# A change to a kernel

A Trainium2 kernel in raw Bass. Each change is traced through the code before it is run; then its result is given, and at the end why.

## The inputs

From the reference program:

~~~python
kernel_name = 'mk_seq_preln_d1_jaxref_r8_6383b8'
~~~

The reference program's inputs, by name, type and shape:

~~~text
L0_attn_x: float32 [8, 512, 128]
L0_attn_Wq: float32 [128, 128]
L0_attn_bq: float32 [128]
L0_attn_Wk: float32 [128, 128]
L0_attn_bk: float32 [128]
L0_attn_Wv: float32 [128, 128]
L0_attn_bv: float32 [128]
L0_attn_q_scale: float32 [8]
L0_attn_q_bias: float32 [8]
L0_attn_k_scale: float32 [8]
L0_attn_k_bias: float32 [8]
L0_attn_v_scale: float32 [8]
L0_attn_v_bias: float32 [8]
L0_attn_Wo: float32 [128, 128]
L0_attn_bo: float32 [128]
L0_ffn_w_gate: int32 [384, 128]
L0_ffn_w_up: int32 [384, 128]
L0_ffn_w_down: int32 [128, 384]
~~~

## The kernel

This version passes the check below. Parts that the changes do not touch are left out, as marked.

~~~python
import numpy as np
import concourse.bass as bass
from concourse import mybir
from contextlib import ExitStack
F32 = mybir.dt.float32
F16 = mybir.dt.float16
I32 = mybir.dt.int32
ALU = mybir.AluOpType
ACT = mybir.ActivationFunctionType
AX = mybir.AxisListType
B, S, D = 8, 512, 128
NH, HD = 16, 8
HID = 384
P = 128
NT = S // P
NF = HID // P
NG = 4
NU = NG * NT
STRIP = 32
HC = HD + 1
NO = 2
SLOTS = 4
SHIFT_SLOT = SLOTS - 1
SHIFT_UNITS = (2.0 ** 15, 2.0 ** 5, 1.0)
SHIFTS = len(SHIFT_UNITS)
LN_EPS, HEAD_EPS = 1e-5, 1e-6
# ... lines 27 to 38 stand in the diff
        7: ["b_x2T"], 8: ["b_g0"], 9: ["b_u0"], 10: ["c_OT0", "b_g1"], 11: ["b_u1"],
# ... lines 40 to 53 stand in the diff
    def same_bank(p):
        return BANK[p] == BANK[piece]
# ... lines 56 to 72 left out
def wait_apart(eng, sem, value, passed):
    at_least(eng, sem, value)
    eng.sem_inc(passed, 1)
def build(nc, x_d, Wq_d, bq_d, Wk_d, bk_d, Wv_d, bv_d, qs_d, qb_d, ks_d, kb_d, vs_d, vb_d, Wo_d, bo_d,
          wg_d, wu_d, wd_d, parts_d, out_d):
    ctx = ExitStack()
    with ctx:
        def sb(name, shape, dt=F32):
            return ctx.enter_context(nc.sbuf_tensor(name, shape, dt))
        def ps(name, shape, dt=F32):
            return ctx.enter_context(nc.psum_tensor(name, shape, dt))
        def sem(name):
            return ctx.enter_context(nc.semaphore(name))
        ident = sb("ident", [P, P])
        wraw = sb("wraw", [P, 6, D])
        head_sum = sb("head_sum", [P, 6 * NH])
        wqkv = sb("wqkv", [P, 6, D])
        affine = sb("affine", [P, 6])
        q_aff = sb("q_aff", [P, 2])
# ... lines 92 to 96 left out
        wg_i = sb("wg_i", [P, NF, D], I32)
        wu_i = sb("wu_i", [P, NF, D], I32)
        wd_i = sb("wd_i", [P, NF, D], I32)
        wg_f = sb("wg_f", [P, NF, D])
        wu_f = sb("wu_f", [P, NF, D])
        wd_f = sb("wd_f", [P, NF, D])
# ... lines 103 to 105 left out
        neg_half = sb("neg_half", [P, NT])
        prm = sb("prm", [P, 4, HD])
# ... lines 108 to 127 stand in the diff
        shift_pick = sb("shift_pick", [P, HD])
# ... lines 129 to 134 stand in the diff
        rs1 = sb("rs1", [P, NT])
        xn = sb("xn", [P, NT, D])
        xnT = sb("xnT", [P, S])
# ... lines 138 to 143 left out
        hv = sb("hv", [P, 3, NT, NH])
        hy = sb("hy", [P, 3, NT, NH])
# ... lines 146 to 148 left out
        parts = sb("parts", [P, 2, 2, S], F16)
        qst = sb("qst", [P, NG, S], F16)
        kst = sb("kst", [P, NG, S], F16)
        vaug = sb("vaug", [P, NT, NH, STRIP])
# ... lines 153 to 155 left out
        on = sb("on", [P, NT, D])
# ... lines 157 to 172 left out
        y = sb("y", [P, NT, D])
        scores = ps("scores", [P, 4, S])
# ... lines 175 to 182 stand in the diff
        parts_stored = sem("parts_stored")
        stackA_loaded = sem("stackA_loaded")
# ... lines 185 to 188 left out
        passed = sem("passed")
        filled = sem("filled")
# ... lines 191 to 196 stand in the diff
        bo2_done = sem("bo2_done")
        wT_filled = sem("wT_filled")
        wT_copied = sem("wT_copied")
        bound_step = sem("bound_step")
        flag_ready = sem("flag_ready")
        shift_step = sem("shift_step")
        shift_filled = sem("shift_filled")
        shift_stored = sem("shift_stored")
# ... lines 205 to 210 stand in the diff
        rs1_done = sem("rs1_done")
        xn_done = sem("xn_done")
        xT_filled = sem("xT_filled")
        xnT_done = sem("xnT_done")
# ... lines 215 to 223 left out
        hv_done = sem("hv_done")
        hv_v_done = sem("hv_v_done")
        seed_done = sem("seed_done")
        newton = sem("newton")
        rsqrt_done = sem("rsqrt_done")
# ... lines 229 to 231 left out
        part_done = sem("part_done")
# ... lines 233 to 269 left out
        read_out.update({f"g{j}": (ga_done, NF, j) for j in range(NF)})
        read_out.update({f"u{j}": (h_done, NF, j) for j in range(NF)})
# ... lines 272 to 278 stand in the diff
        x2Ts = [side[:, 2, :], oacc[:, :]]
        last_gates = [scores[:, j, :] for j in range(NF)]
        last_ups = [scores[:, 3, :], side[:, 0, :], side[:, 1, :]]
        last_downs = [oacc[:, 0:D], side[:, 2, 0:D], scores[:, 0, 0:D], scores[:, 1, 0:D]]
# ... lines 283 to 294 stand in the diff
                    wait_apart(sp, stackB_loaded, 16 * STACK_DMAS * b, passed)
                for part, places in enumerate(PLACES):
                    wait_apart(sp, part_done, 2 * b + part + 1, passed)
                    for which, slot, step, n in places:
                        src = parts[:, part:part + 1, which, :]
# ... lines 300 to 305 stand in the diff
                for which, stack in ((0, qst), (1, kst)):
                    src = parts_d[which].rearrange("(c q) r s -> (q r) c s", c=NG)
                    sp.dma_start(stack[:, 2 * half:2 * half + 2, :], src[:, 2 * half:2 * half + 2, :])\
                      .then_inc(loaded, 16)
            def load_res(b):
                wait_apart(sp, xbo_done, b, passed)
                sp.dma_start(x_res[:, :, :], x_t[b, :, :, :]).then_inc(xres_loaded, 16)
            def store_out(b):
                wait_apart(sp, y_done, b + 1, passed)
                sp.dma_start(out_t[b, :, :, :], y[:, :, :]).then_inc(out_stored, 16)
            def shift_rows(i):
                sp.wait_ge(mx_part_done, SHIFTS * (i + 1))
# ... lines 318 to 321 left out
                sp.wait_ge(maxes_stored, 16 * NH * (i + 1))
                sp.dma_start(qst[:, :, :], parts_d[0].rearrange("(c q) r s -> (q r) c s", c=NG)).then_inc(shift_loaded, 16)
                sp.wait_ge(shift_loaded, 16 * (i + 1))
# ... lines 325 to 343 stand in the diff
            load_res(0)
# ... lines 345 to 353 stand in the diff
            def turn(i, phase):
                load_stack(i, 1, stackB_loaded)
# ... lines 356 to 378 left out
        def _(pool):
# ... lines 380 to 395 left out
            def residual(b):
                pool.wait_ge(xres_loaded, 16 * (b + 1))
                at_least(pool, x2_done, b)
                pool.tensor_tensor(out=x_bo[:, :, :], in0=x_res[:, :, :],
# ... lines 400 to 411 stand in the diff
                    .then_inc(shift_step, 1)
                pool.wait_ge(shift_step, 1)
# ... lines 414 to 426 left out
                pool.wait_ge(shift_step, 8)
                pool.tensor_tensor(out=shift_col[:, 0:1], in0=shift_col[:, 0:1], in1=shift_col[:, 2:3], op=ALU.add)\
# ... lines 429 to 437 stand in the diff
                if "a" in PHASES[phase]:
                    v_squares(i + 1)
                if "b" in PHASES[phase]:
# ... lines 441 to 446 stand in the diff
            turn(B - 2, "near")
            turn(B - 1, "last")
# ... lines 449 to 452 left out
        def _(act):
            for k, src in enumerate((Wq_d, Wk_d, Wv_d)):
# ... lines 455 to 464 stand in the diff
            def copy_o(b, o):
                act.wait_ge(pv_done, NU * b + NU // NO * (o + 1))
                at_least(act, OT_filled, NO * b + o)
                act.activation(osb[:, :], oacc[:, :], ACT.Copy).then_inc(osb_done, 1)
# ... lines 469 to 488 stand in the diff
                    kt = u % NT
                    at_least(act, pv_done, NU * i + u - NT + 1)
                    for c in range(2):
                        act.wait_ge(qk_done, 2 * NU * i + 2 * u + c + 1)
                        act.activation(probs[:, kt, 2 * c:2 * c + 2, :], scores[:, 2 * c:2 * c + 2, :], ACT.Exp,
                                       scale=unscale[:, 0:1].bitcast(F32)).then_inc(exp_done, 1)
                        if c == 0 and u == NU // NO + 1:
# ... lines 496 to 502 stand in the diff
                        tanh(i - 1, j, side[:, BANK[f"b_g{j}"], :])
            turn(0, "first")
# ... lines 505 to 509 left out
            act.wait_ge(pv_done, NU * B)
# ... lines 511 to 516 left out
        def _(pe):
            pe.wait_ge(filled, 3)
            for _ in range(WARM_UP):
                pe.matmul(scores[:, 3, 0:P], ident[:, :], ident[:, :], start=True, stop=True)
            def prepare_later_weights():
                for m, w in enumerate((wg_f, wu_f, wd_f)):
                    pe.wait_ge(ints_floated, m + 1)
# ... lines 524 to 530 stand in the diff
                    done, per_sequence, place = read_out[p[2:]]
                    at_least(pe, done, per_sequence * b + place + 1)
                return side[:, BANK[piece], :]
            def transposes(dst, src, tiles=range(NT)):
                for k, t in enumerate(tiles):
                    last = pe.transpose(dst[:, k * P:(k + 1) * P], src(t), ident[:, :])
                return last
            def strips(out, weights, moving, start=True, stop=True):
                for c in range(NG):
                    cols = slice(STRIP * c, STRIP * (c + 1))
                    last = pe.matmul(out[cols, :], weights[:, cols], moving, start=start, stop=stop)
# ... lines 542 to 607 left out
            def row_max_scores(i):
# ... lines 609 to 616 left out
                wait_apart(pe, mx_taken, NH * NT * (i + 1), passed)
                pe.transpose(scores[0:NH * NT, 0, 0:P], mx[:, :, :], ident[:, :]).then_inc(mxT_filled, 1)
                pe.wait_ge(shift_loaded, 16 * (i + 1))
# ... lines 620 to 642 stand in the diff
                        piece(name, i, [] if name in SECOND_HALVES else occupants_before(phase, i, name))
                    if u >= 1 or phase != "first":
# ... lines 645 to 683 left out
            for j in range(NF):
                pe.wait_ge(h_done, NF * (B - 1) + j + 1)
                for t in range(NT):
                    down = pe.matmul(last_downs[t], hT[:, j, t * P:(t + 1) * P], wdT[:, j, :],
                                     start=(j == 0), stop=(j == NF - 1))
                    if j == NF - 1:
# ... lines 690 to 709 stand in the diff
                dve.wait_ge(bo2_filled, 1)
                dve.tensor_tensor(out=bo2_row[:, :], in0=scores[:, 3, 0:D], in1=bo_row[:, :], op=ALU.add)\
                   .then_inc(bo2_done, 1)
            def score_bound():
                steps = [0]
                def link(ins):
                    steps[0] += 1
                    ins.then_inc(bound_step, 1)
                    dve.wait_ge(bound_step, steps[0])
                dve.wait_ge(prm_loaded, 64)
# ... lines 720 to 722 left out
                link(dve.scalar_tensor_tensor(out=bnd[:, 4:6], in0=bnd[:, 0:2], scalar=float(HD), in1=bnd[:, 2:4],
                                              op0=ALU.mult, op1=ALU.add))
# ... lines 725 to 757 stand in the diff
                    dve.bn_stats(stats[:, t, :], src[:, t, :]).then_inc(stats_done, 1)
                for t in tiles:
                    wait_apart(dve, stats_done, NT * b + t + 1, passed)
                    dve.bn_aggr(mv[:, t, :], stats[:, t, :]).then_inc(mv_done, 1)
            def norm_apply(b, src, dst, mv, rs, rs_done, done, half=None):
                tiles, n = (range(NT), 0) if half is None else (half_tiles[half], half)
                dve.wait_ge(rs_done, b + 1 + n)
# ... lines 765 to 774 stand in the diff
                   .then_inc(xnT_done, 1)
            def centred(b, w):
                name, sem_f = (("e_q", q_filled), ("e_k", k_filled))[w]
                dve.wait_ge(sem_f, b + 1)
                dve.tensor_tensor(out=qk_c[:, w, :, :],
                                  in0=side[:, BANK[name], :].rearrange("p (t d) -> p t d", t=NT),
                                  in1=wqkv[:, 3 + w, :].unsqueeze(1).broadcast_to((P, NT, D)), op=ALU.add)\
                   .then_inc(qkc_done, 1)
            def centred_v(b):
                dve.wait_ge(v_filled, b + 1)
                at_least(dve, vaugB_done, b)
                dve.tensor_tensor(out=v_c[:, :, :],
                                  in0=side[:, BANK["a_v"], :].rearrange("p (t d) -> p t d", t=NT),
                                  in1=wqkv[:, 5, :].unsqueeze(1).broadcast_to((P, NT, D)), op=ALU.add)\
                   .then_inc(vc_done, 1)
            def sums_v(b):
                dve.wait_ge(vsq_done, b + 1)
                dve.reduce_sum(v_sum[:, :], v_sq[:, :, :].rearrange("p t (h d) -> p (t h) d", d=HD), AX.X)\
                   .then_inc(vsum_done, 1)
                dve.wait_ge(vsum_done, b + 1)
                dve.tensor_scalar(hv[:, 2, :, :].rearrange("p t h -> p (t h)"), v_sum[:, :], 1.0 / HD, HEAD_EPS,
                                  ALU.mult, ALU.add).then_inc(hv_v_done, 1)
            def sums_qk(b):
                dve.wait_ge(qksq_done, 2 * (b + 1))
                dve.reduce_sum(qk_sum[:, :], qk_sq[:, :, :, :].rearrange("p w t (h d) -> p (w t h) d", d=HD), AX.X)\
                   .then_inc(qksum_done, 1)
# ... lines 801 to 832 stand in the diff
                                      in1=hy[:, w, :, :].rearrange("p t h -> p (t h)").unsqueeze(2)
                                      .broadcast_to((P, NT * NH, HD)), op=ALU.mult).then_inc(qkn_done, 1)
            def affined(b, w):
                name = ("a_rq", "a_rk")[w]
                dve.wait_ge(r_filled, 2 * b + w + 1)
                sc, bi = ((q_aff[:, 0:1], q_aff[:, 1:2]), (k_aff[:, 0:1], k_aff[:, 1:2]))[w]
                dve.tensor_scalar(qk_f[:, w, :], side[:, BANK[name], :], sc, bi, ALU.mult, ALU.add).then_inc(qkf_done, 1)
            def first_part(b):
                at_least(dve, parts_stored, 16 * PART_DMAS * b)
                dve.wait_ge(qkf_done, 2 * (b + 1))
                dve.tensor_copy(parts[:, 0, :, :], qk_f[:, :, :]).then_inc(part_done, 1)
            def second_part(b):
                dve.wait_ge(part_done, 2 * b + 1)
                dve.tensor_tensor(out=parts[:, 1, :, :], in0=qk_f[:, :, :], in1=parts[:, 0, :, :], op=ALU.subtract)\
                   .then_inc(part_done, 1)
# ... lines 848 to 854 stand in the diff
                    last = dve.tensor_tensor(out=vaug[:, :, hs, HC * k:HC * k + HD], in0=v,
                                             in1=hy[:, 2, :, hs].unsqueeze(3).broadcast_to((P, NT, NG, HD)),
                                             op=ALU.mult)
                last.then_inc(vaugA_done if half == 0 else vaugB_done, 1)
            def divide(b, half):
# ... lines 860 to 864 left out
                for k in range(2):
                    last = dve.reciprocal(rinv[:, k, :, :], o[:, :, :, HC * k + HD])
# ... lines 867 to 909 left out
            def row_maxima(i):
# ... lines 911 to 918 left out
                dve.tensor_scalar(mx_parts[:, 0, :], top, 1.0 / SHIFT_UNITS[0], None, ALU.mult).then_inc(mx_part_done, 1)
                dve.wait_ge(mx_part_done, n + 1)
                dve.scalar_tensor_tensor(out=mx_rest[:, :], in0=mx_parts[:, 0, :], scalar=-SHIFT_UNITS[0], in1=top,
                                         op0=ALU.mult, op1=ALU.add).then_inc(mx_rest_done, 1)
# ... lines 923 to 925 left out
                dve.wait_ge(mx_part_done, n + 2)
# ... lines 927 to 969 stand in the diff
                    fill_v(i, 1)
# ... lines 971 to 997 left out
                if behind:
# ... lines 999 to 1013 stand in the diff
                    silu_up(i - 1, 2)
# ... lines 1015 to 1080 left out
    parts = nc.dram_tensor("parts_dram", (2, P, SLOTS, S), F16, kind="Internal").ap()
# ... lines 1082 to 1085 left out
~~~

## The check

Each version is built for the chip and then run in the instruction-level simulator with its race detector on. The run must end, and the outputs must be finite and agree with the reference within bounds. A version can fail by a data race, a semaphore race, a deadlock, NaN or inf, wrong values, a read of memory that it has not written, or a refusal by the build. The simulator fills memory that was never written with NaN and refuses most reads of bytes that still belong to an earlier tile. The race detector takes semaphore waits and drains, with what follows from them, as order. Queue order serves between TensorE's matmuls and transposes, except in the row-tile case below; on another engine it does not order a compute instruction's write after an earlier compute instruction's read, whatever the distance. It also counts as data races, when nothing orders them, two engines on one PSUM bank and 32-partition quadrant, reads included; two matmuls from different row tiles of one tiling mode into one bank and quadrant; and two Pool instructions in which different Q7 cores both read or both write the same 16 partitions, the cores being counted from each operand's start partition. A wait on an engine's compute instruction covers its earlier compute instructions. Most reads of SBUF or PSUM bytes last written under another tensor's name are refused, padding included.

## Change 1, to the kernel above

~~~diff
--- before.py
+++ after.py
@@ -27,12 +27,11 @@
 W_SCALE = float(np.float32(1.0 / 127.0))
 SCORE_BOUND = 60.0
 RSQRT_SEED = float(0x5F3759DF)
-EXPONENT = 0x7F800000
 UNIT = float(1 << 23)
 BIAS = 127
 TOP = 12
 PLACES = [[(0, 0, 1, 2), (1, 0, 2, 2)], [(0, 2, 1, 1), (1, 1, 1, 1)]]
-WARM_UP = 10
+WARM_UP = 18
 STACK_DMAS = 2
 PART_DMAS = sum(len(p) for p in PLACES)
 SIDE = {0: ["a_v"], 1: ["a_rq"], 2: ["b_OT1", "a_rk"], 3: ["b_onT", "e_xT"], 4: ["b_Wo"], 5: ["e_q"], 6: ["e_k"],
@@ -40,14 +39,18 @@
         12: ["b_g2"], 13: ["b_u2"], 14: ["b_d0"], 15: ["b_d1"]}
 BANK = {"a_v": 1, "a_rq": 2, "b_OT1": 0, "a_rk": 1, "b_onT": 2, "e_xT": 0, "b_Wo": 1, "e_q": 2, "e_k": 0, "b_x2T": 1,
         "b_g0": 2, "b_u0": 0, "c_OT0": 2, "b_g1": 1, "b_u1": 0, "b_g2": 1, "b_u2": 2, "b_d0": 0}
+FIRST_SIDE = {1: ["f_xT"], 2: ["f_q"], 3: ["f_k"], 4: ["a_v"], 6: ["e_xT"], 8: ["a_rq"], 9: ["a_rk", "e_q"], 10: ["e_k"],
+              11: ["c_OT0"]}
+BANK.update({"f_xT": 0, "f_q": 2, "f_k": 0})
 SECOND_HALVES = {"b_d1": "b_d0"}
-SIDE_ORDER = [p for u in range(NU) for p in SIDE.get(u, []) if p not in SECOND_HALVES]
-PHASES = {"first": "ace", "loop": "abce", "near": "abc", "last": "bc"}
-TURNS_AHEAD = {"e": 2, "a": 1, "c": 0, "b": -1}
-PROLOGUE = [("e_xT", -2), ("a_v", -1), ("e_q", -2), ("e_k", -2), ("a_rq", -1), ("a_rk", -1),
-            ("e_xT", -1), ("e_q", -1), ("e_k", -1)]
+PHASES = {"first": "face", "loop": "abce", "near": "abc", "last": "bc"}
+TURNS_AHEAD = {"e": 2, "f": 1, "a": 1, "c": 0, "b": -1}
+PROLOGUE = [("e_xT", -2), ("e_q", -2), ("e_k", -2), ("a_v", -1), ("a_rq", -1), ("a_rk", -1)]
+def slots_of(phase):
+    return FIRST_SIDE if phase == "first" else SIDE
 def pieces_of(phase):
-    return [p for p in SIDE_ORDER if p[0] in PHASES[phase]]
+    return [p for u in range(NU) for p in slots_of(phase).get(u, [])
+            if p[0] in PHASES[phase] and p not in SECOND_HALVES]
 def sequence_of(piece, i):
     return i + TURNS_AHEAD[piece[0]]
 def occupants_before(phase, i, piece):
@@ -108,20 +111,21 @@
         prm2 = sb("prm2", [P, 4, HD])
         bnd = sb("bnd", [P, 8])
         flag = sb("flag", [P, 1], I32)
+        prm_sq = sb("prm_sq", [P, 4, HD])
         size = sb("size", [P, 2, HD])
-        expo = sb("expo", [P, 2, HD], I32)
+        expo = sb("expo", [P, 2, HD])
         expo_sum = sb("expo_sum", [P, HD])
-        expo_top = sb("expo_top", [P, 1])
-        top_half = sb("top_half", [P, 1])
-        joint_raw = sb("joint_raw", [P, 1], I32)
+        expo_top = sb("expo_top", [P, 4])
         joint = sb("joint", [P, 1], I32)
         unscale = sb("unscale", [P, 1], I32)
         aff2 = sb("aff2", [P, 4])
         aff_size = sb("aff_size", [P, 2])
-        aff_expo = sb("aff_expo", [P, 2], I32)
+        aff_expo = sb("aff_expo", [P, 2])
         expo_gap = sb("expo_gap", [P, 1])
         joint_half = sb("joint_half", [P, 1])
-        factor_raw = sb("factor_raw", [P, 1], I32)
+        expo_fit = sb("expo_fit", [P, 1])
+        q_expo = sb("q_expo", [P, 1], I32)
+        k_expo = sb("k_expo", [P, 3])
         factors = sb("factors", [P, 2], I32)
         k_aff = sb("k_aff", [P, 2])
         shift_four = sb("shift_four", [P, NH // 2, HD])
@@ -129,6 +133,7 @@
         shift_col = sb("shift_col", [P, 3])
         shift_fill = sb("shift_fill", [P, 2, S], F16)
         x_in = sb("x_in", [P, NT, D])
+        x_in1 = sb("x_in1", [P, NT, D])
         stats1 = sb("stats1", [P, NT, 6])
         mv1 = sb("mv1", [P, NT, 2])
         ve1 = sb("ve1", [P, NT])
@@ -175,8 +180,12 @@
         oacc = ps("oacc", [P, S])
         side = ps("side", [P, 3, S])
         w_loaded = sem("w_loaded")
+        b_loaded = sem("b_loaded")
+        group_loaded = sem("group_loaded")
+        x1_loaded = sem("x1_loaded")
         prm_loaded = sem("prm_loaded")
         wi_loaded = sem("wi_loaded")
+        qk_aff_loaded = sem("qk_aff_loaded")
         aux_loaded = sem("aux_loaded")
         x_loaded = sem("x_loaded")
         xres_loaded = sem("xres_loaded")
@@ -191,6 +200,7 @@
         consts = sem("consts")
         head_sums_done = sem("head_sums_done")
         w_centred = sem("w_centred")
+        squares_own = sem("squares_own")
         small_done = sem("small_done")
         ints_floated = sem("ints_floated")
         bo2_filled = sem("bo2_filled")
@@ -205,6 +215,7 @@
         shift_cleared = sem("shift_cleared")
         size_step = sem("size_step")
         unscale_done = sem("unscale_done")
+        qk_aff_done = sem("qk_aff_done")
         stats1_done = sem("stats1_done")
         mv1_done = sem("mv1_done")
         ve1_done = sem("ve1_done")
@@ -272,7 +283,7 @@
         x_t = x_d.rearrange("b (p t) d -> b p t d", t=NT)
         out_t = out_d.rearrange("b (p t) d -> b p t d", t=NT)
         head_vec = [qs_d, qb_d, ks_d, kb_d, vs_d, vb_d]
-        N_W, N_AUX = 3 + 3, 6 + 2
+        N_W, N_QK_AFF, N_AUX = 3, 4, 2 + 2
         OTs = [side[:, 1, :], side[:, 0, :]]
         onTs = [scores[:, 1, :], scores[:, 2, :]]
         Wos = [scores[:, 0, :], scores[:, 3, :]]
@@ -283,12 +294,25 @@
         HALF_TILES = NT // 2
         half_cols = [slice(0, S // 2), slice(S // 2, S)]
         half_tiles = [range(0, HALF_TILES), range(HALF_TILES, NT)]
+        def store_own_parts(eng, which):
+            for part, places in enumerate(PLACES):
+                eng.wait_ge(part_done, part + 1)
+                for w, slot, step, n in places:
+                    if w == which:
+                        src = parts[:, part:part + 1, which, :]
+                        eng.dma_start(parts_d[which, :, slot:slot + step * (n - 1) + 1:step, :],
+                                      src if n == 1 else src.broadcast_to((P, n, S))).then_inc(parts_stored, 16)
+        def load_first_groups(eng, which, stack):
+            eng.wait_ge(parts_stored, 16 * PART_DMAS)
+            src = parts_d[which].rearrange("(c q) r s -> (q r) c s", c=NG)
+            for g, loaded in ((0, group_loaded), (1, stackA_loaded)):
+                eng.dma_start(stack[:, g, :], src[:, g, :]).then_inc(loaded, 16)
         block = ctx.enter_context(nc.Block())
         @block.sync
         def _(sp):
             def load_x(b):
                 if not (isinstance(b, int) and b == 0):
-                    wait_apart(sp, xn_done, NT * b, passed)
+                    wait_apart(sp, xn_done, NT * (1 if isinstance(b, int) and b == 2 else b), passed)
                 sp.dma_start(x_in[:, :, :], x_t[b, :, :, :]).then_inc(x_loaded, 16)
             def store_parts(b):
                 if not (isinstance(b, int) and b == 0):
@@ -300,6 +324,8 @@
                         sp.dma_start(parts_d[which, :, slot:slot + step * (n - 1) + 1:step, :],
                                      src if n == 1 else src.broadcast_to((P, n, S))).then_inc(parts_stored, 16)
             def load_stack(b, half, loaded):
+                if isinstance(b, int) and b == 0:
+                    assert half == 1
                 wait_apart(sp, parts_stored, 16 * PART_DMAS * (b + 1), passed)
                 if not (isinstance(b, int) and b == 0):
                     wait_apart(sp, qk_done, 2 * NU * b - (NU if half == 0 else 0), passed)
@@ -325,19 +351,22 @@
                 sp.dma_start(parts_d[0, :, SHIFT_SLOT, :], shift_fill[:, 0, :]).then_inc(shift_cleared, 16)
                 wait_apart(sp, shift_cleared, 16 * (i + 1), passed)
             load_x(0)
-            sp.wait_ge(w_loaded, 16 * N_W)
+            for k, src in enumerate(head_vec[:4]):
+                sp.dma_start(prm[:, k, :], src.rearrange("(a n) -> a n", a=1).broadcast_to((P, HD)))\
+                  .then_inc(prm_loaded, 16)
+            def load_affine(k, loaded):
+                sp.dma_start(affine[:, k:k + 1],
+                             head_vec[k].rearrange("(a d b) -> a d b", a=1, b=1).broadcast_to((NH, HD, 1)))\
+                  .then_inc(loaded, 16)
+            for k in range(4):
+                load_affine(k, qk_aff_loaded)
+            sp.dma_start(x_in1[:, :, :], x_t[1, :, :, :]).then_inc(x1_loaded, 16)
             for dst, src in ((wg_i, wg_d.rearrange("(j p) d -> p j d", p=P)),
                              (wu_i, wu_d.rearrange("(j p) d -> p j d", p=P)),
                              (wd_i, wd_d.rearrange("p (j h) -> p j h", j=NF))):
                 sp.dma_start(dst[:, :, :], src).then_inc(wi_loaded, 16)
-            load_x(1)
-            for k, src in enumerate(head_vec[:4]):
-                sp.dma_start(prm[:, k, :], src.rearrange("(a n) -> a n", a=1).broadcast_to((P, HD)))\
-                  .then_inc(prm_loaded, 16)
-            for k, src in enumerate(head_vec):
-                sp.dma_start(affine[:, k:k + 1],
-                             src.rearrange("(a d b) -> a d b", a=1, b=1).broadcast_to((NH, HD, 1)))\
-                  .then_inc(aux_loaded, 16)
+            for k in range(4, 6):
+                load_affine(k, aux_loaded)
             sp.dma_start(wo_raw[:, :], Wo_d).then_inc(aux_loaded, 16)
             sp.dma_start(bo_row[:, :], bo_d.rearrange("(a n) -> a n", a=1).broadcast_to((P, D)))\
               .then_inc(aux_loaded, 16)
@@ -345,9 +374,9 @@
             sp.wait_ge(shift_filled, 2)
             for which in range(2):
                 sp.dma_start(parts_d[which, :, SHIFT_SLOT, :], shift_fill[:, which, :]).then_inc(shift_stored, 16)
-            store_parts(0)
+            store_own_parts(sp, 0)
             sp.wait_ge(shift_stored, 32)
-            load_stack(0, 0, stackA_loaded)
+            load_first_groups(sp, 0, qst)
             load_x(2)
             sp.wait_ge(flag_ready, 1)
             needs_max = sp.value_load(flag[0:1, 0:1], min_val=0, max_val=1)
@@ -400,12 +429,44 @@
                                    in1=bo2_row[:, :].unsqueeze(1).broadcast_to((P, NT, D)), op=ALU.add)\
                     .then_inc(xbo_done, 1)
             norm_power(0, mv1, ve1, rs1, mv1_done, ve1_done, rs1_done)
-            pool.memset(vaug[:, :, :, :], 0.0).then_inc(filled, 1)
-            pool.wait_ge(filled, 4)
-            for k in range(2):
-                ones = vaug[:, :, :, HC * k + HD].rearrange("p t (o k j) -> p k (t o) j", k=2, j=NG)[:, k, :, :]
-                pool.memset(ones, 1.0).then_inc(consts, 1)
             pool.memset(shift_fill[:, 0, :], 0.0).then_inc(shift_filled, 1)
+            def factors_of_scores():
+                steps = [0]
+                def link(ins):
+                    steps[0] += 1
+                    ins.then_inc(size_step, 1)
+                    pool.wait_ge(size_step, steps[0])
+                pool.wait_ge(prm_loaded, 64)
+                link(pool.tensor_tensor(out=prm_sq[:, :, :], in0=prm[:, :, :], in1=prm[:, :, :], op=ALU.mult))
+                link(pool.tensor_tensor(out=size[:, :, :], in0=prm_sq[:, 0:4:2, :], in1=prm_sq[:, 1:4:2, :], op=ALU.add))
+                link(pool.tensor_scalar(expo[:, :, :], size[:, :, :].bitcast(I32), 1.0 / UNIT, None, ALU.mult))
+                link(pool.tensor_tensor(out=expo_sum[:, :], in0=expo[:, 0, :], in1=expo[:, 1, :], op=ALU.add))
+                one = [expo_sum[:, d:d + 1] for d in range(HD)]
+                link(pool.tensor_scalar(expo_top[:, 0:1], one[0], one[1], one[2], ALU.max, ALU.max))
+                link(pool.tensor_scalar(expo_top[:, 1:2], expo_top[:, 0:1], one[3], one[4], ALU.max, ALU.max))
+                link(pool.tensor_scalar(expo_top[:, 2:3], expo_top[:, 1:2], one[5], one[6], ALU.max, ALU.max))
+                link(pool.tensor_scalar(expo_top[:, 3:4], expo_top[:, 2:3], one[7], 102.0, ALU.max, ALU.max))
+                link(pool.tensor_scalar(joint[:, :], expo_top[:, 3:4], -0.5, float(2 * TOP + 2 * BIAS),
+                                        ALU.mult, ALU.add))
+                pool.tensor_scalar(unscale[:, :], joint[:, :], -UNIT, 2 * BIAS * UNIT, ALU.mult, ALU.add)\
+                    .then_inc(unscale_done, 1)
+                pool.wait_ge(qk_aff_loaded, 16 * N_QK_AFF)
+                link(pool.tensor_tensor(out=aff2[:, :], in0=affine[:, 0:4], in1=affine[:, 0:4], op=ALU.mult))
+                link(pool.tensor_tensor(out=aff_size[:, :], in0=aff2[:, 0:4:2], in1=aff2[:, 1:4:2], op=ALU.add))
+                link(pool.tensor_scalar(aff_expo[:, :], aff_size[:, :].bitcast(I32), 0.25 / UNIT, None, ALU.mult))
+                link(pool.tensor_tensor(out=expo_gap[:, :], in0=aff_expo[:, 1:2], in1=aff_expo[:, 0:1], op=ALU.subtract))
+                link(pool.tensor_scalar(joint_half[:, :], joint[:, :], 0.5, 0.5 * BIAS, ALU.mult, ALU.add))
+                link(pool.tensor_tensor(out=expo_fit[:, :], in0=expo_gap[:, :], in1=joint_half[:, :], op=ALU.add))
+                link(pool.tensor_scalar(q_expo[:, :], expo_fit[:, :], 1.0, None, ALU.mult))
+                link(pool.tensor_scalar(factors[:, 0:1], q_expo[:, :], UNIT, None, ALU.mult))
+                link(pool.tensor_scalar(k_expo[:, 0:1], q_expo[:, :], -1.0, float(BIAS), ALU.mult, ALU.add))
+                link(pool.tensor_scalar(k_expo[:, 1:2], joint[:, :], 1.0, None, ALU.mult))
+                link(pool.tensor_tensor(out=k_expo[:, 2:3], in0=k_expo[:, 0:1], in1=k_expo[:, 1:2], op=ALU.add))
+                link(pool.tensor_scalar(factors[:, 1:2], k_expo[:, 2:3], UNIT, None, ALU.mult))
+                pool.tensor_scalar(q_aff[:, :], affine[:, 0:2], factors[:, 0:1].bitcast(F32), HD ** -0.5,
+                                   ALU.mult, ALU.mult).then_inc(qk_aff_done, 1)
+                pool.tensor_scalar(k_aff[:, :], affine[:, 2:4], factors[:, 1:2].bitcast(F32), None, ALU.mult)\
+                    .then_inc(qk_aff_done, 1)
             def shift_units():
                 rows = ident[:, :].rearrange("p (h d) -> p h d", d=HD)
                 pool.tensor_tensor(out=shift_four[:, :, :], in0=rows[:, 0:8, :], in1=rows[:, 8:16, :], op=ALU.add)\
@@ -429,9 +490,15 @@
                     .then_inc(shift_step, 1)
                 pool.wait_ge(shift_step, 9)
                 pool.tensor_copy(shift_fill[:, 1, :], shift_col[:, 0:1].broadcast_to((P, S))).then_inc(shift_filled, 1)
+            factors_of_scores()
             shift_units()
+            pool.wait_ge(xn_done, NT)
+            pool.memset(vaug[:, :, :, :], 0.0).then_inc(filled, 1)
+            pool.wait_ge(filled, 4)
+            for k in range(2):
+                ones = vaug[:, :, :, HC * k + HD].rearrange("p t (o k j) -> p k (t o) j", k=2, j=NG)[:, k, :, :]
+                pool.memset(ones, 1.0).then_inc(consts, 1)
             norm_power(1, mv1, ve1, rs1, mv1_done, ve1_done, rs1_done)
-            pool.wait_ge(bo2_done, 1)
             def turn(i, phase):
                 if "e" in PHASES[phase]:
                     norm_power(i + 2, mv1, ve1, rs1, mv1_done, ve1_done, rs1_done)
@@ -441,6 +508,7 @@
                     residual(i - 1)
                     norm_power(i - 1, mv2, ve2, rs2, mv2_done, ve2_done, rs2_done)
             turn(0, "first")
+            pool.wait_ge(bo2_done, 1)
             turn(1, "loop")
             with pool.Fori(2, B - 2) as i:
                 turn(i, "loop")
@@ -455,10 +523,11 @@
                 act.dma_start(wraw[:, k, :], src).then_inc(w_loaded, 16)
             for k, src in enumerate((bq_d, bk_d, bv_d)):
                 act.dma_start(wraw[:, 3 + k, :], src.rearrange("(a n) -> a n", a=1).broadcast_to((P, D)))\
-                   .then_inc(w_loaded, 16)
-            act.wait_ge(wi_loaded, 48)
-            for dst, src, factor in ((wg_f, wg_i, W_SCALE), (wu_f, wu_i, W_SCALE), (wd_f, wd_i, W_SCALE / 2)):
-                act.activation(dst[:, :, :], src[:, :, :], ACT.Copy, scale=factor).then_inc(ints_floated, 1)
+                   .then_inc(b_loaded, 16)
+            def floats():
+                act.wait_ge(wi_loaded, 48)
+                for dst, src, factor in ((wg_f, wg_i, W_SCALE), (wu_f, wu_i, W_SCALE), (wd_f, wd_i, W_SCALE / 2)):
+                    act.activation(dst[:, :, :], src[:, :, :], ACT.Copy, scale=factor).then_inc(ints_floated, 1)
             def tanh(b, j, gate):
                 act.wait_ge(g_filled, NF * b + j + 1)
                 act.activation(th[:, j, :], gate, ACT.Tanh, scale=0.5).then_inc(tanh_done, 1)
@@ -469,20 +538,21 @@
             def square(b, w):
                 act.wait_ge(qkc_done, 2 * b + w + 1)
                 act.activation(qk_sq[:, w, :, :], qk_c[:, w, :, :], ACT.Square).then_inc(qksq_done, 1)
+            square(0, 0)
+            square(0, 1)
             act.wait_ge(vc_done, 1)
             act.activation(v_sq[:, :, :], v_c[:, :, :], ACT.Square).then_inc(vsq_done, 1)
-            square(0, 0)
-            square(0, 1)
+            floats()
             for m, wT in enumerate((wgT, wuT, wdT)):
                 act.wait_ge(wT_filled, m + 1)
                 act.activation(wT[:, :, :], scores[:, m, 0:NF * P].rearrange("p (j d) -> p j d", j=NF), ACT.Copy)\
                    .then_inc(wT_copied, 1)
-            act.wait_ge(xT_filled, 2)
-            act.activation(xnT[:, :], side[:, BANK["e_xT"], :], ACT.Copy).then_inc(xnT_done, 1)
-            square(1, 0)
-            square(1, 1)
+            store_own_parts(act, 1)
+            act.wait_ge(shift_stored, 32)
+            load_first_groups(act, 1, kst)
             act.wait_ge(unscale_done, 1)
             SQUARES_AT = {6: 0, 7: 1}
+            FIRST_SQUARES_AT = {3: (1, 0), 4: (1, 1), 10: (2, 0), 11: (2, 1)}
             TANH_AT = {8: 0, 10: 1, 12: 2}
             def turn(i, phase):
                 for u in range(NU):
@@ -496,7 +566,9 @@
                             copy_o(i, 0)
                     if u == 0 and "b" in PHASES[phase]:
                         copy_o(i - 1, 1)
-                    if "e" in PHASES[phase] and u in SQUARES_AT:
+                    if phase == "first" and u in FIRST_SQUARES_AT:
+                        square(*FIRST_SQUARES_AT[u])
+                    if phase == "loop" and u in SQUARES_AT:
                         square(i + 2, SQUARES_AT[u])
                     if "b" in PHASES[phase] and u in TANH_AT:
                         j = TANH_AT[u]
@@ -524,7 +596,7 @@
                     for j in range(NF):
                         last = pe.transpose(scores[:, m, j * P:(j + 1) * P], w[:, j, :], ident[:, :])
                     last.then_inc(wT_filled, 1)
-                pe.wait_ge(small_done, 4)
+                pe.wait_ge(small_done, 2)
                 pe.matmul(scores[:, 3, 0:D], vb_rep[:, :], wo_raw[:, :], start=True, stop=True).then_inc(bo2_filled, 1)
             def bank_free(occupants, piece):
                 for p, b in occupants:
@@ -620,23 +692,29 @@
             for k, (name, turn_before) in enumerate(PROLOGUE):
                 if k == 1:
                     pe.wait_ge(w_centred, 1)
-                if name == "a_rq":
-                    prepare_later_weights()
                 piece(name, turn_before, occupant_in_prologue(k))
+            prepare_later_weights()
             pe.wait_ge(wT_copied, 3)
             pe.wait_ge(bo2_done, 1)
             pe.wait_ge(flag_ready, 1)
             needs_max = pe.value_load(flag[0:1, 0:1], min_val=0, max_val=1)
             def turn(i, phase):
-                pe.wait_ge(stackA_loaded, 16 * STACK_DMAS * (i + 1))
+                if phase == "first":
+                    pe.wait_ge(group_loaded, 32)
+                else:
+                    pe.wait_ge(stackA_loaded, 16 * STACK_DMAS * (i + 1))
                 with pe.If(needs_max > 0):
+                    if phase == "first":
+                        pe.wait_ge(stackA_loaded, 16 * STACK_DMAS)
                     pe.wait_ge(stackB_loaded, 16 * STACK_DMAS * (i + 1))
                     at_least(pe, exp_done, 2 * NU * i)
                     row_max_scores(i)
                 for u in range(NU):
+                    if phase == "first" and u == NT:
+                        pe.wait_ge(stackA_loaded, 16 * STACK_DMAS)
                     if u == NU // 2:
                         pe.wait_ge(stackB_loaded, 16 * STACK_DMAS * (i + 1))
-                    todo = [p for p in SIDE[u] if p[0] in PHASES[phase]]
+                    todo = [p for p in slots_of(phase).get(u, []) if p[0] in PHASES[phase]]
                     scores_of(i, u, 0)
                     scores_of(i, u, 1)
                     for name in todo:
@@ -690,20 +768,21 @@
                         down.then_inc(d_filled, 1)
         @block.vector
         def _(dve):
+            def centre(rows, loaded, n, k):
+                dve.wait_ge(loaded, 16 * n)
+                heads = wraw[:, rows, :].rearrange("p k (h d) -> p (k h) d", d=HD)
+                sums = head_sum[:, 3 * NH * k:3 * NH * (k + 1)]
+                dve.reduce_sum(sums, heads, AX.X).then_inc(head_sums_done, 1)
+                dve.wait_ge(head_sums_done, k + 1)
+                dve.scalar_tensor_tensor(out=wqkv[:, rows, :].rearrange("p k (h d) -> p (k h) d", d=HD),
+                                         in0=sums.unsqueeze(2).broadcast_to((P, 3 * NH, HD)),
+                                         scalar=-1.0 / HD, in1=heads, op0=ALU.mult, op1=ALU.add).then_inc(w_centred, 1)
             def centre_weights():
-                dve.wait_ge(w_loaded, 16 * N_W)
-                heads = wraw[:, :, :].rearrange("p k (h d) -> p (k h) d", d=HD)
-                dve.reduce_sum(head_sum[:, :], heads, AX.X).then_inc(head_sums_done, 1)
-                dve.wait_ge(head_sums_done, 1)
-                dve.scalar_tensor_tensor(out=wqkv[:, :, :].rearrange("p k (h d) -> p (k h) d", d=HD),
-                                         in0=head_sum[:, :].unsqueeze(2).broadcast_to((P, 6 * NH, HD)),
-                                         scalar=-1.0 / HD, in1=heads, op0=ALU.mult, op1=ALU.add).then_inc(w_centred, 1)
+                centre(slice(0, 3), w_loaded, N_W, 0)
+            def centre_biases():
+                centre(slice(3, 6), b_loaded, 3, 1)
             def prepare_small():
                 dve.wait_ge(aux_loaded, 16 * N_AUX)
-                dve.tensor_scalar(q_aff[:, :], affine[:, 0:2], factors[:, 0:1].bitcast(F32), HD ** -0.5,
-                                  ALU.mult, ALU.mult).then_inc(small_done, 1)
-                dve.tensor_scalar(k_aff[:, :], affine[:, 2:4], factors[:, 1:2].bitcast(F32), None, ALU.mult)\
-                   .then_inc(small_done, 1)
                 dve.tensor_copy(vb_rep[:, :], affine[:, 5:6].broadcast_to((P, P))).then_inc(small_done, 1)
                 dve.tensor_scalar(wo[:, :], wo_raw[:, :], affine[:, 4:5], None, ALU.mult).then_inc(small_done, 1)
             def output_bias():
@@ -725,33 +804,6 @@
                 link(dve.tensor_tensor(out=bnd[:, 6:7], in0=bnd[:, 4:5], in1=bnd[:, 5:6], op=ALU.mult))
                 link(dve.tensor_scalar(bnd[:, 7:8], bnd[:, 6:7], SCORE_BOUND ** 2 * HD / 4, -1.0, ALU.is_le, ALU.mult))
                 dve.tensor_scalar(flag[:, :], bnd[:, 7:8], 1.0, None, ALU.add).then_inc(flag_ready, 1)
-            def score_factors():
-                steps = [0]
-                def link(ins):
-                    steps[0] += 1
-                    ins.then_inc(size_step, 1)
-                    dve.wait_ge(size_step, steps[0])
-                dve.wait_ge(bound_step, 1)
-                link(dve.tensor_tensor(out=size[:, :, :], in0=prm2[:, 0:4:2, :], in1=prm2[:, 1:4:2, :], op=ALU.add))
-                link(dve.tensor_scalar(expo[:, :, :], size[:, :, :].bitcast(I32), EXPONENT, None, ALU.bitwise_and))
-                link(dve.tensor_tensor(out=expo_sum[:, :], in0=expo[:, 0, :], in1=expo[:, 1, :], op=ALU.add))
-                link(dve.reduce_max(expo_top[:, :], expo_sum[:, :], AX.X))
-                link(dve.tensor_scalar(top_half[:, :], expo_top[:, :], 102 * UNIT, -0.5, ALU.max, ALU.mult))
-                link(dve.tensor_scalar(joint_raw[:, :], top_half[:, :], (2 * TOP + 2 * BIAS) * UNIT, None, ALU.add))
-                link(dve.tensor_scalar(joint[:, :], joint_raw[:, :], EXPONENT, None, ALU.bitwise_and))
-                dve.tensor_scalar(unscale[:, :], joint[:, :], -1.0, 2 * BIAS * UNIT, ALU.mult, ALU.add)\
-                   .then_inc(unscale_done, 1)
-                dve.wait_ge(aux_loaded, 16 * N_AUX)
-                link(dve.tensor_tensor(out=aff2[:, :], in0=affine[:, 0:4], in1=affine[:, 0:4], op=ALU.mult))
-                link(dve.tensor_tensor(out=aff_size[:, :], in0=aff2[:, 0:4:2], in1=aff2[:, 1:4:2], op=ALU.add))
-                link(dve.tensor_scalar(aff_expo[:, :], aff_size[:, :].bitcast(I32), EXPONENT, None, ALU.bitwise_and))
-                link(dve.tensor_tensor(out=expo_gap[:, :], in0=aff_expo[:, 1:2], in1=aff_expo[:, 0:1], op=ALU.subtract))
-                link(dve.tensor_scalar(joint_half[:, :], joint[:, :], 0.5, 0.5 * BIAS * UNIT, ALU.mult, ALU.add))
-                link(dve.scalar_tensor_tensor(out=factor_raw[:, :], in0=expo_gap[:, :], scalar=0.25,
-                                              in1=joint_half[:, :], op0=ALU.mult, op1=ALU.add))
-                link(dve.tensor_scalar(factors[:, 0:1], factor_raw[:, :], EXPONENT, None, ALU.bitwise_and))
-                link(dve.scalar_tensor_tensor(out=factors[:, 1:2], in0=joint[:, :], scalar=BIAS * UNIT,
-                                              in1=factors[:, 0:1], op0=ALU.add, op1=ALU.subtract))
             def norm_stats(b, src, stats, mv, src_ready, stats_done, mv_done, tiles=range(NT)):
                 src_ready()
                 for t in tiles:
@@ -765,10 +817,17 @@
                 for t in tiles:
                     dve.tensor_scalar(dst[:, t, :], src[:, t, :], mv[:, t, 0:1], rs[:, t:t + 1],
                                       ALU.subtract, ALU.mult).then_inc(done, 1)
+            def x_source(b):
+                return x_in1 if isinstance(b, int) and b == 1 else x_in
+            def x_arrived(b):
+                if isinstance(b, int) and b < 2:
+                    dve.wait_ge((x_loaded, x1_loaded)[b], 16)
+                else:
+                    dve.wait_ge(x_loaded, 16 * b)
             def ln1_stats(b):
-                norm_stats(b, x_in, stats1, mv1, lambda: dve.wait_ge(x_loaded, 16 * (b + 1)), stats1_done, mv1_done)
+                norm_stats(b, x_source(b), stats1, mv1, lambda: x_arrived(b), stats1_done, mv1_done)
             def ln1_apply(b):
-                norm_apply(b, x_in, xn, mv1, rs1, rs1_done, xn_done)
+                norm_apply(b, x_source(b), xn, mv1, rs1, rs1_done, xn_done)
             def copy_xT(b):
                 dve.wait_ge(xT_filled, b + 1)
                 dve.tensor_copy(xnT[:, :], side[:, BANK["e_xT"], :])\
@@ -801,32 +860,31 @@
                 dve.wait_ge(qksum_done, b + 1)
                 dve.tensor_scalar(hv[:, 0:2, :, :].rearrange("p w t h -> p (w t h)"), qk_sum[:, :], 1.0 / HD, HEAD_EPS,
                                   ALU.mult, ALU.add).then_inc(hv_done, 1)
-            def variances(b, v_ready, with_qk=True):
-                if with_qk:
-                    dve.wait_ge(hv_done, b + 1)
-                dve.wait_ge(hv_v_done, v_ready)
-                dve.tensor_scalar(hy[:, :, :, :].bitcast(I32), hv[:, :, :, :].bitcast(I32), -0.5, RSQRT_SEED,
-                                  ALU.mult, ALU.add).then_inc(seed_done, 1)
-                dve.wait_ge(seed_done, b + 1)
-                newton_step(b, 0)
+            n_qk = 2 * NT * NH
             v_all, y_all, t_all = (z[:, :, :, :].rearrange("p w t h -> p (w t h)") for z in (hv, hy, ht))
-            def newton_step(b, k):
+            RUN_OF_QK, RUN_OF_V = slice(0, n_qk), slice(n_qk, n_qk + NT * NH)
+            def newton_step(run, k, cols):
                 def step(ins, n):
                     ins.then_inc(newton, 1)
-                    dve.wait_ge(newton, 8 * b + 3 * k + n)
-                step(dve.tensor_tensor(out=t_all, in0=y_all, in1=y_all, op=ALU.mult), 1)
-                step(dve.scalar_tensor_tensor(out=t_all, in0=t_all, scalar=-0.5, in1=v_all,
-                                              op0=ALU.mult, op1=ALU.mult), 2)
+                    dve.wait_ge(newton, 8 * run + 3 * k + n)
+                v, y, t = v_all[:, cols], y_all[:, cols], t_all[:, cols]
+                step(dve.tensor_tensor(out=t, in0=y, in1=y, op=ALU.mult), 1)
+                step(dve.scalar_tensor_tensor(out=t, in0=t, scalar=-0.5, in1=v, op0=ALU.mult, op1=ALU.mult), 2)
+                last = dve.scalar_tensor_tensor(out=y, in0=t, scalar=1.5, in1=y, op0=ALU.add, op1=ALU.mult)
                 if k < 2:
-                    step(dve.scalar_tensor_tensor(out=y_all, in0=t_all, scalar=1.5, in1=y_all,
-                                                  op0=ALU.add, op1=ALU.mult), 3)
-            def rsqrt_end(b):
-                newton_step(b, 1)
-                newton_step(b, 2)
-                dve.scalar_tensor_tensor(out=y_all, in0=t_all, scalar=1.5, in1=y_all, op0=ALU.add, op1=ALU.mult)\
-                   .then_inc(rsqrt_done, 1)
+                    step(last, 3)
+                else:
+                    last.then_inc(rsqrt_done, 1)
+            def rsqrt_begin(run, cols=slice(0, n_qk + NT * NH)):
+                dve.tensor_scalar(y_all[:, cols].bitcast(I32), v_all[:, cols].bitcast(I32), -0.5, RSQRT_SEED,
+                                  ALU.mult, ALU.add).then_inc(seed_done, 1)
+                dve.wait_ge(seed_done, run + 1)
+                newton_step(run, 0, cols)
+            def rsqrt_end(run, cols=slice(0, n_qk + NT * NH)):
+                newton_step(run, 1, cols)
+                newton_step(run, 2, cols)
             def heads_normed(b):
-                dve.wait_ge(rsqrt_done, b + 1)
+                dve.wait_ge(rsqrt_done, 1 if isinstance(b, int) and b == 0 else b + 2)
                 for w in range(2):
                     dve.tensor_tensor(out=qk_n[:, w, :, :].rearrange("p t (h d) -> p (t h) d", d=HD),
                                       in0=qk_c[:, w, :, :].rearrange("p t (h d) -> p (t h) d", d=HD),
@@ -848,7 +906,7 @@
             def fill_v(b, half):
                 at_least(dve, pv_done, NU * b - (NU // 2 if half == 0 else 0))
                 if half == 0:
-                    dve.wait_ge(rsqrt_done, 1 if isinstance(b, int) and b == 0 else b + 2)
+                    dve.wait_ge(rsqrt_done, 2 if isinstance(b, int) and b == 0 else b + 3)
                 for k in range(2):
                     hs = slice(NG * (2 * half + k), NG * (2 * half + k + 1))
                     v = v_c[:, :, :].rearrange("p t (h d) -> p t h d", d=HD)[:, :, hs, :]
@@ -927,43 +985,71 @@
                 dve.scalar_tensor_tensor(out=mx_parts[:, 2, :], in0=mx_parts[:, 1, :], scalar=-SHIFT_UNITS[1],
                                          in1=mx_rest[:, :], op0=ALU.mult, op1=ALU.add).then_inc(mx_part_done, 1)
             ln1_stats(0)
+            centre_weights()
             ln1_apply(0)
-            centre_weights()
             copy_xT(0)
-            ln1_stats(1)
-            centred_v(0)
+            centre_biases()
+            dve.wait_ge(w_centred, 2)
             centred(0, 0)
             centred(0, 1)
-            score_bound()
-            score_factors()
-            sums_v(0)
+            centred_v(0)
             sums_qk(0)
-            variances(0, 1)
-            prepare_small()
-            rsqrt_end(0)
+            dve.wait_ge(hv_done, 1)
+            rsqrt_begin(0, RUN_OF_QK)
+            rsqrt_end(0, RUN_OF_QK)
             heads_normed(0)
-            ln1_apply(1)
-            dve.wait_ge(small_done, 4)
+            dve.wait_ge(qk_aff_done, 2)
             affined(0, 0)
             affined(0, 1)
             first_part(0)
             second_part(0)
-            output_bias()
+            score_bound()
+            ln1_stats(1)
+            prepare_small()
+            sums_v(0)
+            dve.wait_ge(hv_v_done, 1)
+            rsqrt_begin(1, RUN_OF_V)
+            rsqrt_end(1, RUN_OF_V)
             dve.wait_ge(consts, 2)
             fill_v(0, 0)
-            centred(1, 0)
-            centred(1, 1)
+            output_bias()
+            ln1_apply(1)
             fill_v(0, 1)
-            sums_qk(1)
-            variances(1, 1)
-            rsqrt_end(1)
-            heads_normed(1)
             dve.wait_ge(flag_ready, 1)
             needs_max = dve.value_load(flag[0:1, 0:1], min_val=0, max_val=1)
             def turn(i, phase):
                 early, ahead, behind = (k in PHASES[phase] for k in "eab")
                 with dve.If(needs_max > 0):
                     row_maxima(i)
+                if phase == "first":
+                    copy_xT(1)
+                    ln1_stats(2)
+                    centred(1, 0)
+                    centred(1, 1)
+                    ln1_apply(2)
+                    centred_v(1)
+                    sums_qk(1)
+                    dve.wait_ge(hv_done, 2)
+                    rsqrt_begin(2)
+                    rsqrt_end(2)
+                    heads_normed(1)
+                    copy_xT(2)
+                    affined(1, 0)
+                    affined(1, 1)
+                    first_part(1)
+                    centred(2, 0)
+                    second_part(1)
+                    centred(2, 1)
+                    sums_v(1)
+                    divide(0, 0)
+                    sums_qk(2)
+                    dve.wait_ge(hv_done, 3)
+                    dve.wait_ge(hv_v_done, 2)
+                    rsqrt_begin(3)
+                    rsqrt_end(3)
+                    heads_normed(2)
+                    fill_v(1, 0)
+                    return
                 if early:
                     ln1_stats(i + 2)
                 if phase != "first":
@@ -999,15 +1085,18 @@
                     copy_x2T(i - 1)
                 if early:
                     sums_qk(i + 2)
+                if early:
+                    dve.wait_ge(hv_done, i + 3)
                 if ahead:
-                    variances(i + 2, i + 2, early)
+                    dve.wait_ge(hv_v_done, i + 2)
+                    rsqrt_begin(i + 3)
                 if behind:
                     silu_up(i - 1, 0)
                 divide(i, 0)
                 if behind:
                     silu_up(i - 1, 1)
                 if ahead:
-                    rsqrt_end(i + 2)
+                    rsqrt_end(i + 3)
                 if early:
                     heads_normed(i + 2)
                 if behind:
~~~

### Trace

1. Hunks in order.
   - Constants: `WARM_UP` 18; `FIRST_SIDE`, a new `PROLOGUE`, `slots_of`, an `f` class in side banks 0/2.
   - Buffers: `prm_sq`, `x_in1`, `expo_fit`, `q_expo`, `k_expo`; `expo`/`aff_expo` become F32.
   - Semaphores: `b_loaded`, `group_loaded`, `x1_loaded`, `qk_aff_loaded`, `squares_own`, `qk_aff_done`.
   - SP/ACT: each stores its own parts and loads the first two groups of its stack; x of sequence 1 goes to `x_in1`.
   - Pool: takes the scale factors and moves the `vaug` memsets.
   - ACT: `floats` moves; squares of sequence 1 enter turn 0, and those of sequence 2 move there to u = 10 and 11.
   - PE: split waits for the first stacks.
   - DVE: split centring, Newton runs on column ranges, a written-out first turn.

2. Load counts. `w_loaded` gets 3 DMAs against `N_W` = 3; `b_loaded` 3 against `16 * 3`; `qk_aff_loaded` 4; `aux_loaded` gets affine 4 and 5, `wo_raw`, `bo_row`, which is 64 = 16*4. `small_done` has two increments left, and PE waits 2. `centred` reads `wqkv[:, 3 + w]` after `dve.wait_ge(w_centred, 2)`; PE's first projection needs only `w_centred` 1, the weights.

3. x buffers. `load_x(0)` raises `x_loaded` to 16, `load_x(2)` to 32, and `x_arrived(2)` waits 16*2. For b = 3, 48. `load_x(2)` waits `xn_done` 4, so `ln1_apply(0)` has finished with `x_in`; sequence 1 uses `x_in1`. `load_x(3)` waits 12, after `ln1_apply(2)`. The counts meet.

4. Is `mv1`/`rs1` rewritten under a reader? `ln1_stats(1)` follows `copy_xT(0)`, whose `xT_filled` wait depends on PE having seen the normalised tiles. Pool rewrites `rs1` for sequence 1 after the added `pool.wait_ge(xn_done, NT)`. For sequence 2, Pool's `mv1_done` wait lies behind DVE's `copy_xT(1)`. `xn` itself is rewritten only after the matching `copy_xT`. `xnT` for sequence 1 is written after `centred(0, *)` and `centred_v(0)` saw the projections filled; for sequence 2 after the same three of sequence 1. All of these are semaphore chains, not queue order.

5. Newton runs. Columns: `n_qk` = 2*4*16 = 128, V is 128..191, matching `hv` [3, NT, NH]. Each run raises `newton` by 3+3+2 = 8, `seed_done` by 1, `rsqrt_done` by 1. Run 0 (qk of 0) gives 1, run 1 (V of 0) 2, run 2 (qk of 1) 3, run 3 (qk of 2, V of 1) 4. `heads_normed` waits 1, 3, 4; `fill_v(0,0)` 2; `fill_v(1,0)` 4. Loop i=1 is run 4, giving 5, and `heads_normed(3)` waits 5. Near, i=6: run 9 gives 10, `fill_v(7,0)` waits 10.

6. Run 2 covers all columns, so it recomputes V of sequence 0 and overwrites `hy[:, 2]`. Does this race with `fill_v(0, 1)`? DVE queue order does not protect it. `centred_v(1)` comes earlier with `at_least(dve, vaugB_done, b)`, b=1, so both fills have ended. For the qk columns, `heads_normed(0)` is covered by `affined(0, *)` through `r_filled`; before run 3, `affined(1, 1)` does it for sequence 1. `ht` is free after the `rsqrt_done` waits. `hv` V is rewritten by `sums_v(1)` after `heads_normed(1)` waited 3.

7. `qk_c` and `qk_n` in turn 0. `centred(1, w)` writes after `r_filled` 2, and squares of sequence 0 ended before `sums_qk(0)`. `centred(2, w)` comes after `affined(1, 1)`. `heads_normed(2)` rewrites `qk_n` after `r_filled` 4. `qk_sq` of the next sequence waits `qkc_done`, which DVE raises after the previous `qksum_done`.

8. Does `affined(1, 0)` overwrite `qk_f` while `second_part(0)` reads it? `affined` waits `r_filled` 3, from PE at u=8; PE had waited `group_loaded` 32, whose DMAs follow `parts_stored` 64, which follows `part_done` 2. Ordered.

9. Stack loads. Two queues each store two of four `PLACES`, totalling `PART_DMAS` = 4; both wait 64. Group 0 gives 16+16 on `group_loaded`, group 1 the same on `stackA_loaded`. PE waits 32 at turn start and 32 at u=4; the max branch takes both before its scores. Both engines wait `shift_stored` 32 before reading the shift slot. Could SP's `store_parts(1)` overwrite `parts_d[1]` while ACT's DMAs still read it? Its `part_done` 3 wait follows PE's u=8, after the `stackA_loaded` wait at u=4. That closes it, although SP never waits on those ACT loads directly.

10. Deadlock in the prologue. ACT floats before PE's `prepare_later_weights`; ACT then waits `wT_filled` 3, needing only `ints_floated`. PE's `small_done` comes after DVE's `second_part(0)`, which needs Pool's `qk_aff_done` and no later ACT work. `fill_v(0,0)` needs `consts`, which Pool reaches after `xn_done` 4. `output_bias` follows, then PE's `bo2_done`. Moving Pool's `bo2_done` wait behind turn 0 leaves it before the first `residual`, in turn 1. No cycle.

11. Deadlock in turn 0. f_q at u=2 needs `copy_xT(1)`; ACT's square at u=3 needs `centred(1,0)`. f_k at u=3 reuses bank 0 after `copy_xT(1)`. a_rq at u=8 needs `heads_normed(1)`, hence squares at u=3 and 4. e_q at u=9 needs bank 2, freed by `affined(1,0)`. ACT's u=10 square needs `centred(2,0)`, fed by u=9; u=11 needs `centred(2,1)`, fed by e_k at u=10. c_OT0 at u=11 needs `osb_done` from ACT's u=9, and DVE reaches `divide(0,0)` before `sums_qk(2)`. It advances. Final occupants of side banks 0, 1, 2 are e_k, a_rk, c_OT0, as in the earlier first turn. The bodies of `piece` and `occupants_before` are left out.

12. Pool arithmetic. With sizes near 1: `expo` 127 each, sum 254, `joint` = -127+278 = 151, `unscale` exponent 103, i.e. 2^-24. `q_expo` = 75.5+63.5 = 139; `k_expo` = -12+151 = 139: factors 2^12 each. For any rounding, k's exponent is 127 - q + joint, so the factors' product always cancels `unscale`; whole exponents times `UNIT` are exact in fp32. The largest normalised head value, about 2.8 times 2^12, leaves ample fp16 room. Pairs of pointer scalars are both fp32; every operand is in SBUF, as GpSimd needs, and each dependent step has a `size_step` wait.

13. Weighing. No printed access lacks an order and no count is short. The riskiest new access is the full-width run 2 over V columns, closed by `at_least(dve, vaugB_done, b)` in `centred_v(1)`; next is SP overwriting DRAM that ACT's DMAs read, closed through PE's `stackA_loaded` wait. What remains is the unseen dispatch of the `f_` names and the removed `SIDE_ORDER`. The forecast is a pass.

Verdict before the run: it passes the check (chance of passing: 80 in 100).

### Result

The version passed the check. It also gave the right result on a Trainium2 chip.

## Why change 1 passed

A near version failed with a semaphore race:

~~~text
SemaphoreRace: SP (I-61) increments semaphore 107:x_loaded from 16 to 32 and is not ordered after DVE (I-4119)'s wait for it >= 16, which can be met by SP (I-52) (incremented it to 16) and also by this update: on hardware the wait may pass after either.
~~~

From that version to this one:

~~~diff
--- before.py
+++ after.py
@@ -183,4 +183,5 @@
         b_loaded = sem("b_loaded")
         group_loaded = sem("group_loaded")
+        x1_loaded = sem("x1_loaded")
         prm_loaded = sem("prm_loaded")
         wi_loaded = sem("wi_loaded")
@@ -360,5 +361,5 @@
             for k in range(4):
                 load_affine(k, qk_aff_loaded)
-            sp.dma_start(x_in1[:, :, :], x_t[1, :, :, :]).then_inc(x_loaded, 16)
+            sp.dma_start(x_in1[:, :, :], x_t[1, :, :, :]).then_inc(x1_loaded, 16)
             for dst, src in ((wg_i, wg_d.rearrange("(j p) d -> p j d", p=P)),
                              (wu_i, wu_d.rearrange("(j p) d -> p j d", p=P)),
@@ -819,6 +820,11 @@
             def x_source(b):
                 return x_in1 if isinstance(b, int) and b == 1 else x_in
+            def x_arrived(b):
+                if isinstance(b, int) and b < 2:
+                    dve.wait_ge((x_loaded, x1_loaded)[b], 16)
+                else:
+                    dve.wait_ge(x_loaded, 16 * b)
             def ln1_stats(b):
-                norm_stats(b, x_source(b), stats1, mv1, lambda: dve.wait_ge(x_loaded, 16 * (b + 1)), stats1_done, mv1_done)
+                norm_stats(b, x_source(b), stats1, mv1, lambda: x_arrived(b), stats1_done, mv1_done)
             def ln1_apply(b):
                 norm_apply(b, x_source(b), xn, mv1, rs1, rs1_done, xn_done)
~~~

The easiest place to break was the early load of sequence 1. SP issues it into `x_in1` after eight small DMAs, with no wait on DVE. In the near version it raised `x_loaded`, the same semaphore as `load_x(0)`, while `ln1_stats(0)` waited for 16.

The message names SP (I-61) taking `x_loaded` from 16 to 32, not ordered after DVE (I-4119)'s wait for 16. In SP's program order `load_x(0)` is the first raise of `x_loaded`, to 16, and in the near version the `x_in1` load is the next, to 32, so I-52 is `load_x(0)` and I-61 the `x_in1` load; the eight DMAs between them fit the numbers. The rule behind the message: a wait that another increment can also meet is a race when that increment is ordered neither after the wait nor after the increments the wait counted. The Trainium skill's DMA page gives the reason: two DMAs in flight on one semaphore can fill each other's count, so the wait may pass before `x_in` has wholly landed.

Here the load uses `.then_inc(x1_loaded, 16)`, and `dve.wait_ge((x_loaded, x1_loaded)[b], 16)` picks the semaphore. The next raise of `x_loaded` is `load_x(2)`, held by `wait_apart` on `xn_done` at `NT * 1` = 4. `ln1_apply(0)` supplies that after the wait for 16 has passed. Later sequences wait `16 * b`: 32, then 48. The simulator and the chip both accepted this version; the near version on a chip: not run.

The trace in hindsight. Step 3 decided it: separate `x1_loaded`, `load_x(2)` held at `xn_done` 4, counts 16, 32, 48 recounted right. It closed buffer reuse and "The counts meet", but did not ask whether an unordered increment could meet the wait for 16, so the real risk was closed only in part; step 13 ranked other accesses as riskiest.

Step 10 is false in "needing only `ints_floated`": `prepare_later_weights()` now stands after the `PROLOGUE` loop, so `wT_filled` also needs PE through `a_rq` and `a_rk`, which need DVE's `heads_normed(0)`. The squares behind that precede `floats()` on ACT, so no cycle arises.

Step 11's bank order leans on the left-out `piece` and `occupants_before`; the pass settles that doubt for this build.

To carry over. When a load is moved early or given a second buffer, check that each increment of its semaphore that an earlier wait does not count is ordered after that wait or after the increments that the wait counts; matching final counts do not show this.
